# A change to a kernel

A Trainium2 kernel in raw Bass. Each change is traced through the code before it is run; then its result is given, and at the end why.

## The inputs

From the reference program:

~~~python
kernel_name = 'mk_hybrid_d1_jaxref_r8_27fb6d'
~~~

The reference program's inputs, by name, type and shape:

~~~text
L0_attn_a_hidden_states: float32 [2, 512, 512]
L0_attn_a_in_proj_w: float32 [18560, 512]
L0_attn_a_conv_w: float32 [10240, 1, 4]
L0_attn_a_conv_b: float32 [10240]
L0_attn_a_dt_bias: float32 [128]
L0_attn_a_A_log: float32 [128]
L0_attn_a_D: float32 [128]
L0_attn_a_norm_w: float32 [8192]
L0_attn_a_out_proj_w: float32 [512, 8192]
L0_attn_b_weight: float32 [512, 512]
L0_attn_b_mask: int32 [512, 512]
L0_ffn_gate_w: float32 [16, 512]
L0_ffn_w_gate_up: float32 [16, 256, 512]
L0_ffn_w_down: float32 [16, 512, 128]
L0_ffn_shared_w_gate_up: float32 [1024, 512]
L0_ffn_shared_w_down: float32 [512, 512]
~~~

## The kernel

This version passes the check below. Parts that the changes do not touch are left out, as marked.

~~~python
import concourse.bass as bass
from concourse import mybir
from contextlib import ExitStack
TOK, HID = 1024, 512
BATCH = 2
SEQ = TOK // BATCH
HEADS, HD, STATE, GROUPS = 128, 64, 128, 8
DIN = HEADS * HD
GW = DIN // GROUPS
GH = HEADS // GROUPS
TAPS = 4
EPS = 1e-5
P = 128
TT = TOK // P
CH = SEQ // P
KT = HID // P
XT = GW // P
CONV = 2 + XT
EXPERTS, SHARED = 16, 4
BLOCKS = EXPERTS + SHARED
def hybrid_layer(nc, x_d, wconv_d, wgate_d, wout_d, wdt_d, cpar_d, gpar_d, dtb_d, alog_d,
                 wsp_d, mask_d, wr_d, wffn_d, out_d, heads_scratch, rows_scratch):
    f32, f32r, bf16 = mybir.dt.float32, mybir.dt.float32r, mybir.dt.bfloat16
    i32, u32 = mybir.dt.int32, mybir.dt.uint32
    ALU = mybir.AluOpType
    ACT = mybir.ActivationFunctionType
    AX = mybir.AxisListType.X
    ctx = ExitStack()
    with ctx:
        def sb(name, shape, dt=f32):
            return ctx.enter_context(nc.sbuf_tensor(name, shape, dt))
        def sem(name):
            return ctx.enter_context(nc.semaphore(name))
        X = sb("X", [P, TT, HID])
        xh = sb("xh", [P, KT, TOK], f32r)
        xl = sb("xl", [P, KT, TOK], f32r)
        NRAW = 4
        raw = sb("raw", [P, NRAW, HID])
        wh = sb("wh", [P, 10, HID], f32r)
        wl = sb("wl", [P, 10, HID], f32r)
        ah = sb("ah", [P, 2, 4, P], f32r)
        al = sb("al", [P, 2, 4, P], f32r)
        cv = sb("cv", [P, 4, SEQ])
        BT = sb("BT", [P, TOK])
        CT = sb("CT", [P, TOK])
        Bt = sb("Bt", [P, TT, P])
        G = sb("G", [P, TT, P])
        Y = sb("Y", [P, TT, GW])
        xs = sb("xs", [P, 2, CH, P])
        xd = sb("xd", [P, CH - 1, P])
        L = sb("L", [P, 4, SEQ])
        S = sb("S", [P, 2, CH - 1, P])
        yo = sb("yo", [P, CH - 1, P])
        gt = sb("gt", [P, 2, HID])
        junk = sb("junk", [P, 2, HID], bf16)
        hp = sb("hp", [P, TT, 5, GH])
        rows = sb("rows", [P, TOK], bf16)
        cpar = sb("cpar", [P, CONV, TAPS + 1])
        gpar = sb("gpar", [P, XT + GH])
        ident = sb("ident", [P, P])
        pick_last = sb("pick_last", [P, P])
# ... lines 62 to 91 left out
        bank = [ctx.enter_context(nc.psum_tensor(f"bank{n}", [P, HID], f32)) for n in range(8)]
        TR, LB, DG, SO = 3, (4, 5), 6, 7
        def b4(n):
            return bank[n][:, :].rearrange("p (a b) -> p a b", a=4)
        Yf = Y[:, :, :].rearrange("p a b -> p (a b)")
        HPW = TT * 5 * GH
# ... lines 98 to 122 left out
        NCONV, NGATE = CONV * BATCH, 2 * TT
        NBIG = NCONV + NGATE + TT
        UNITS = XT * BATCH
        PIECES = CONV + 2 * KT + XT
        per = {}
        def counted(name, n):
            s = sem(name)
            per[name] = (s, n)
            return name
        w_hi = counted("w_hi", PIECES)
        w_lo = counted("w_lo", PIECES - XT)
        wo_lo = counted("wo_lo", XT)
        big_mm = counted("big_mm", NBIG)
        res_ok = counted("res_ok", TT)
        tap0 = counted("tap0", NCONV)
        taps = counted("taps", NCONV * 3)
        conv_th = counted("conv_th", NCONV)
        conv_1p = counted("conv_1p", NCONV)
        conv_ok = counted("conv_ok", NCONV)
        tr_mm = counted("tr_mm", 2 + 2 + UNITS + 2 * TT)
        tr_act = counted("tr_act", 2 + UNITS)
        g_ok = counted("g_ok", 2)
        row_mm = counted("row_mm", 2 * UNITS)
        decay_ok = counted("decay_ok", 2 * UNITS)
        lg_ok = counted("lg_ok", 2 * UNITS)
        xs_ok = counted("xs_ok", UNITS)
        xd_ok = counted("xd_ok", UNITS)
        st_mm = counted("st_mm", UNITS)
        s_step = counted("s_step", 2 * UNITS)
        s_ok = counted("s_ok", UNITS)
        off_mm = counted("off_mm", UNITS)
        off_ok = counted("off_ok", UNITS)
        diag_mm = counted("diag_mm", UNITS)
        ydiag_ok = counted("ydiag_ok", UNITS)
        y_ok = counted("y_ok", UNITS)
        gate_th = counted("gate_th", NGATE)
        gate_ok = counted("gate_ok", NGATE)
        y_gated = counted("y_gated", NGATE)
# ... lines 161 to 168 left out
        cpar_in, gpar_in, hp_in, rows_in = sem("cpar_in"), sem("gpar_in"), sem("hp_in"), sem("rows_in")
        f_hi = counted("f_hi", 6)
        f_lo = counted("f_lo", 6)
# ... lines 172 to 177 left out
        a_lo = counted("a_lo", 4)
# ... lines 179 to 186 left out
        FIT = BLOCKS // 2
        def inc(instr, name, n=1):
            instr.then_inc(per[name][0], n)
        def now(eng, name, i, n):
            eng.wait_ge(per[name][0], per[name][1] * (i + 1) + n)
        def before(eng, name, i, n):
            eng.wait_ge(per[name][0], per[name][1] * i + n)
        def credit(eng, names):
            for name in names:
                eng.sem_inc(per[name][0], per[name][1])
        def phase_end(eng, n):
            eng.drain().then_inc(phase, 1)
            eng.wait_ge(phase, 4 * n)
        W_SLOT = [0, 1, 2, 3, 4, 5, 6, 7, 8, 9, 2, 3, 4, 5, 0, 1, 8, 9, 2, 3, 4, 5, 6, 7, 8, 9]
        W_LAST = ([2 * p + 2 for p in range(CONV)] + [NCONV + TT] * KT + [NCONV + 2 * TT] * KT + [NBIG] * XT)
        W_TICK = [0, 0] + [2 * p - 3 for p in range(2, CONV)] + [16, 16, 17, 18, 20, 21, 22, 23] \
            + [28, 29, 30, 31, 32, 33, 36, 36]
        def earlier(slots, p):
            for q in range(p - 1, -1, -1):
                if slots[q] == slots[p]:
                    return q, False
            for q in range(len(slots) - 1, p - 1, -1):
                if slots[q] == slots[p]:
                    return q, True
        def w_slot_free(eng, i, p):
            q, prev = earlier(W_SLOT, p)
            (before if prev else now)(eng, big_mm, i, W_LAST[q])
        R_SLOT = [p % NRAW for p in range(PIECES)]
        R_COUNT = [R_SLOT.count(n) for n in range(NRAW)]
        def raw_arrived(eng, i, p):
            n = R_SLOT[p]
            eng.wait_ge(raw_in[n], (i * R_COUNT[n] + R_SLOT[:p + 1].count(n)) * 16)
        def piece_split(eng, i, p, wait=now):
            if p < PIECES - XT:
                wait(eng, w_lo, i, p + 1)
            else:
                wait(eng, wo_lo, i, p - (PIECES - XT) + 1)
        def big_bank(k):
            return k % 3
        def big_bank_free(eng, i, k):
            q, wait = (k - 3, now) if k >= 3 else (max(q for q in range(NBIG) if q % 3 == k), before)
            if q < NCONV:
                wait(eng, taps, i, 3 * q + 3)
            elif q < NCONV + NGATE:
                wait(eng, gate_ok, i, q - NCONV + 1)
            else:
                wait(eng, res_ok, i, q - NCONV - NGATE + 1)
        TR_ORDER = ["B0", "B1", "G0", "G1"] + [f"x{u}" for u in range(UNITS)] \
            + [f"y{t}.{m}" for t in range(TT) for m in range(2)]
        def tr_done(eng, i, what):
            now(eng, tr_mm, i, TR_ORDER.index(what) + 1)
        def tr_bank_free(eng, i, what):
            n = TR_ORDER.index(what)
            last, wait = (TR_ORDER[n - 1], now) if n else (TR_ORDER[-1], before)
            if last[0] == "B":
                wait(eng, tr_act, i, int(last[1]) + 1)
            elif last[0] == "G":
                wait(eng, g_ok, i, int(last[1]) + 1)
            elif last[0] == "x":
                wait(eng, tr_act, i, 2 + int(last[1:]) + 1)
            else:
                t, m = map(int, last[1:].split("."))
                wait(eng, y_lo, i, 2 * t + m + 1)
        T_B, T_G, T_X, A_, B_, C_, D_ = 3, 6, 8, 9, 10, 11, 11
        def unit(u):
            return u // 2, u % 2
        NORM_AT = NCONV + NGATE + 2
        def y_evac(k):
            first = NCONV + NGATE
            if k == first - 3:
                return [(0, 0)]
            if k == first - 1:
                return [(0, 1)]
            t = k - first
            return [(t, 0), (t, 1)] if 1 <= t < TT else []
        def conv_unit(k):
            return k // 2, k % 2
        def gate_unit(k):
            return (k - NCONV) // TT, (k - NCONV) % TT
        PH_LN0, PH_PREP, PH_MIXER, PH_LN1, PH_FFN1, PH_LN2, PH_SP, PH_LN3, PH_FFN2 = range(1, 10)
        PREP = dict(scan=21, tokc=29, diff=30, tables=31, cend=30, act=38)
        FFN_ORDER = [("gu", 0, 0), ("gu", 0, 1), ("dn", 0, 0), ("gu", 1, 0), ("dn", 0, 1), ("gu", 1, 1),
                     ("dn", 1, 0), ("dn", 1, 1)]
        DN_LAST = (TT, 2 * TT)
        A_LAST = (4, 8, 12, 16)
        def dn_index(a, t):
            return a * TT + t
        block = ctx.enter_context(nc.Block())
        @block.sync
        def _(sp):
            xv = x_d.rearrange("(t p) h -> p t h", p=P)
            for n in range(4):
                sp.dma_start(X[:, 2 * n:2 * n + 2, :], xv[:, 2 * n:2 * n + 2, :]).then_inc(x_in[n], 16)
            sp.dma_start(raw[:, 3, :], wdt_d).then_inc(dtw_in, 16)
            sp.dma_start(dtb[:, :], dtb_d).then_inc(par_in, 16)
            sp.dma_start(alog[:, :], alog_d).then_inc(par_in, 16)
            sp.dma_start(rraw[:, :, :], wr_d).then_inc(rt_in, 16)
            sp.wait_ge(dve_self, 1)
            with sp.Fori(0, GROUPS) as i:
                before(sp, conv_ok, i, NCONV)
                sp.dma_start(cpar[:, :, :], cpar_d[i]).then_inc(cpar_in, 16)
                before(sp, wo_lo, i, XT)
                before(sp, ydiag_ok, i, UNITS)
                sp.dma_start(gpar[:, :], gpar_d[i]).then_inc(gpar_in, 16)
                for p in range(PIECES):
                    q, prev = earlier(R_SLOT, p)
                    piece_split(sp, i, q, before if prev else now)
                    if p < CONV:
                        src = wconv_d[i, p]
                    elif p < CONV + 2 * KT:
                        src = wgate_d[i, p - CONV]
                    else:
                        src = wout_d[i, p - CONV - 2 * KT]
                    sp.dma_start(raw[:, R_SLOT[p], :], src).then_inc(raw_in[R_SLOT[p]], 16)
            now(sp, w_lo, GROUPS - 1, PIECES - XT)
            now(sp, wo_lo, GROUPS - 1, XT)
            for run in range(2):
                if run == 0:
                    sp.wait_ge(phase, 4 * PH_MIXER)
                    sp.dma_start(wsp, wsp_d.rearrange("k p n -> p k n")).then_inc(sp_in, 16)
                    sp.dma_start(mski, mask_d.rearrange("k p n -> p k n")).then_inc(spm_in, 16)
                with sp.Fori(run * FIT, run * FIT + FIT) as i:
                    for p in range(6):
                        if p < NRAW:
                            before(sp, f_lo, i, {0: 5, 1: 6, 2: 3, 3: 4}[p])
                        else:
                            now(sp, f_lo, i, p - NRAW + 1)
                        sp.dma_start(raw[:, p % NRAW, :], wffn_d[(i - run * FIT) * 6 + p]).then_inc(
                            fraw_in[p % NRAW], 16)
            sp.wait_ge(phase, 4 * PH_FFN2)
            sp.dma_start(out_d.rearrange("(t p) h -> p t h", p=P), X[:, :, :]).then_inc(out_done, 16)
            sp.wait_ge(out_done, 16)
        def fraw_arrived(eng, i, p):
            eng.wait_ge(fraw_in[p % NRAW], 16 * (i * (2 if p % NRAW < 2 else 1) + (2 if p >= NRAW else 1)))
        @block.gpsimd
        def _(pool):
            credit(pool, (w_lo, conv_1p, conv_ok, xd_ok, y_ok, y_gated, f_lo, a_lo))
            steps = [0]
            def step(instr):
                steps[0] += 1
                instr.then_inc(pool_self, 1)
                pool.wait_ge(pool_self, steps[0])
            step(pool.memset(ident[:, :], 0.0))
# ... lines 330 to 353 left out
            step(pool.memset(comb[:, EXPERTS:BLOCKS, :], 0.5))
            pool.sem_inc(const_ok, 1)
            phase_end(pool, PH_LN0)
            phase_end(pool, PH_PREP)
            with pool.Fori(0, GROUPS) as i:
                for k in range(NBIG + 4):
                    for p in range(PIECES - XT):
                        if W_TICK[p] == k:
                            now(pool, w_hi, i, p + 1)
                            inc(pool.tensor_tensor(wl[:, W_SLOT[p], :], raw[:, R_SLOT[p], :],
                                                   wh[:, W_SLOT[p], :], ALU.subtract), w_lo)
                    u = k - (D_ + 1)
                    if 0 <= u < UNITS:
                        pair, b = unit(u)
                        now(pool, ydiag_ok, i, u + 1)
                        now(pool, off_ok, i, u + 1)
                        dst = Y[:, b * CH + 1:(b + 1) * CH, pair * P:(pair + 1) * P]
                        inc(pool.tensor_tensor(dst, dst, yo[:, :, :], ALU.add), y_ok)
                    kc = k - 1
                    if 0 <= kc < NCONV:
                        tile, b = conv_unit(kc)
                        dst = cv[:, kc % 4, :] if tile >= 2 else (BT, CT)[tile][:, b * SEQ:(b + 1) * SEQ]
                        now(pool, conv_th, i, kc + 1)
                        inc(pool.tensor_scalar(gt[:, kc % 2, :], gt[:, kc % 2, :], 1.0, None, ALU.add), conv_1p)
                        now(pool, conv_1p, i, kc + 1)
                        inc(pool.tensor_tensor(dst, dst, gt[:, kc % 2, :], ALU.mult), conv_ok)
                    u = k - (B_ - 1)
                    if 0 <= u < UNITS:
                        pair, b = unit(u)
                        if u == 0:
                            pool.wait_ge(hp_in, 16 * (i + 1))
                        now(pool, xs_ok, i, u + 1)
                        if u:
                            now(pool, st_mm, i, u)
                        else:
                            before(pool, st_mm, i, UNITS)
                        inc(pool.tensor_tensor(
                            xd[:, :, :].rearrange("p c (h d) -> p c h d", d=HD),
                            xs[:, u % 2, 0:CH - 1, :].rearrange("p c (h d) -> p c h d", d=HD),
                            hp[:, b * CH:b * CH + CH - 1, 3, 2 * pair:2 * pair + 2].unsqueeze(3)
                            .to_broadcast([P, CH - 1, 2, HD]), ALU.mult), xd_ok)
                    kg = k - 1
                    if NCONV <= kg < NCONV + NGATE:
                        half, t = gate_unit(kg)
                        n = kg - NCONV
                        now(pool, gate_ok, i, n + 1)
                        now(pool, y_ok, i, UNITS // 2 * (half + 1))
                        dst = Y[:, t, half * HID:(half + 1) * HID]
                        inc(pool.tensor_tensor(dst, dst, gt[:, n % 2, :], ALU.mult), y_gated)
            phase_end(pool, PH_MIXER)
            phase_end(pool, PH_LN1)
# ... lines 405 to 410 left out
                    def w_part(p):
                        now(pool, f_hi, i, p + 1)
                        inc(pool.tensor_tensor(wl[:, p, :], raw[:, p % NRAW, :], wh[:, p, :],
                                               ALU.subtract), f_lo)
                    def a_part(j):
                        now(pool, a_hi, i, j + 1)
                        inc(pool.tensor_tensor(al[:, j % 2, :, :].rearrange("p a b -> p (a b)"),
                                               gt[:, j % 2, :],
                                               ah[:, j % 2, :, :].rearrange("p a b -> p (a b)"),
                                               ALU.subtract), a_lo)
# ... lines 421 to 429 left out
        def _(act):
            credit(act, (w_hi, tap0, conv_th, tr_act, g_ok, decay_ok, gate_th, sq_ok, nrm_sd, y_hi, f_hi, f_th, a_hi))
            steps = [0]
            def step(instr):
                steps[0] += 1
                instr.then_inc(act_step, 1)
                return steps[0]
            def layer_norm(n):
                act.wait_ge(ln_mv, TT * (n + 1))
                nc.scalar.activation(sd8[:, :], mv[:, :, 1], ACT.Sqrt, bias=eps_c[:, 0:1]).then_inc(ln_sd, 1)
                for t in range(TT):
                    act.wait_ge(ln_tr, n * TT + t + 1)
                    nc.scalar.activation(xh[:, :, t * P:(t + 1) * P], b4(t), ACT.Copy).then_inc(ln_hi, 1)
            act.wait_ge(const_ok, 1)
            layer_norm(0)
            act.wait_ge(dtw_in, 16)
            nc.scalar.activation(wh[:, 0, :], raw[:, 3, :], ACT.Copy).then_inc(act_step, 1)
            steps[0] += 1
            act.wait_ge(par_in, 32)
# ... lines 449 to 480 left out
            with act.Fori(0, GROUPS) as i:
                before(act, off_ok, i, UNITS)
                before(act, xd_ok, i, UNITS)
                before(act, decay_ok, i, 2 * UNITS)
                act.dma_start(hp[:, :, :, :].rearrange("p a b c -> p (a b c)"),
                              heads_scratch[i]).then_inc(hp_in, 16)
                before(act, row_mm, i, 2 * UNITS)
                act.dma_start(rows[0:3 * GH, :], rows_scratch[i]).then_inc(rows_in, 16)
                for k in range(NBIG + 4):
                    for p in range(PIECES):
                        if W_TICK[p] == k:
                            raw_arrived(act, i, p)
                            w_slot_free(act, i, p)
                            kt = p - (PIECES - XT)
                            if kt == 0:
                                act.wait_ge(gpar_in, 16 * (i + 1))
                            scale = gpar[:, kt:kt + 1] if kt >= 0 else 1.0
                            inc(nc.scalar.activation(wh[:, W_SLOT[p], :], raw[:, R_SLOT[p], :], ACT.Copy,
                                                     scale=scale), w_hi)
                    if k - T_G in (1, 2):
                        b = k - T_G - 1
                        tr_done(act, i, f"G{b}")
                        if b == 0:
                            before(act, lg_ok, i, 2 * UNITS)
                        inc(nc.scalar.activation(G[:, b * CH:(b + 1) * CH, :], b4(TR), ACT.Copy,
                                                 scale=0.25), g_ok)
                    if k - T_B in (1, 2):
                        b = k - T_B - 1
# ... lines 509 to 514 left out
                    if 0 <= u < UNITS:
                        pair, b = unit(u)
                        tr_done(act, i, f"x{u}")
                        if u == 0:
                            before(act, tr_mm, i, len(TR_ORDER))
                            before(act, sq_ok, i, NGATE)
                        inc(nc.scalar.activation(Y[:, b * CH:(b + 1) * CH, pair * P:(pair + 1) * P], b4(TR),
                                                 ACT.Copy, scale=0.5), tr_act)
                    if k < NCONV:
                        tile, b = conv_unit(k)
                        if k == 0:
                            act.wait_ge(cpar_in, 16 * (i + 1))
                        now(act, big_mm, i, k + 1)
                        if tile >= 2 and k - 4 < 4:
                            before(act, tr_mm, i, TR_ORDER.index(f"x{UNITS - 4 + k - 4}") + 1)
                        elif tile >= 2:
                            tr_done(act, i, f"x{k - 8}")
                        elif tile == 0:
                            before(act, tr_mm, i, 4)
                        else:
                            before(act, off_mm, i, UNITS)
                        dst = cv[:, k % 4, :] if tile >= 2 else (BT, CT)[tile][:, b * SEQ:(b + 1) * SEQ]
                        inc(nc.scalar.activation(dst, bank[big_bank(k)][:, :], ACT.Identity,
                                                 scale=cpar[:, tile, TAPS - 1:TAPS],
                                                 bias=cpar[:, tile, TAPS:TAPS + 1]), tap0)
                    kc = k - 1
                    if 0 <= kc < NCONV:
                        tile, b = conv_unit(kc)
                        src = cv[:, kc % 4, :] if tile >= 2 else (BT, CT)[tile][:, b * SEQ:(b + 1) * SEQ]
                        now(act, taps, i, 3 * kc + 3)
                        if kc >= 2:
                            now(act, conv_ok, i, kc - 1)
                        else:
                            before(act, y_gated, i, NGATE)
                        inc(nc.scalar.activation(gt[:, kc % 2, :], src, ACT.Tanh, scale=0.5), conv_th)
                    u = k - A_
                    if 0 <= u < UNITS:
                        pair, b = unit(u)
                        for h in range(2):
                            n = 2 * u + h
                            if n == 0:
                                act.wait_ge(hp_in, 16 * (i + 1))
                            now(act, row_mm, i, n + 1)
                            if u >= 2:
# ... lines 559 to 561 left out
                            for c in range(CH):
                                last = nc.scalar.activation(
                                    L[:, n % 4, c * P:(c + 1) * P], bank[LB[h]][:, c * P:(c + 1) * P], ACT.Exp,
                                    bias=hp[:, b * CH + c, 0, 2 * pair + h:2 * pair + h + 1])
                            inc(last, decay_ok)
                    if NCONV <= k < NCONV + NGATE:
                        n = k - NCONV
                        now(act, big_mm, i, k + 1)
                        if n >= 2:
                            now(act, y_gated, i, n - 1)
                        else:
                            now(act, conv_ok, i, NCONV)
                        inc(nc.scalar.activation(gt[:, n % 2, :], bank[big_bank(k)][:, :], ACT.Tanh,
                                                 scale=0.5), gate_th)
                    ks = k - 2
                    if NCONV <= ks < NCONV + NGATE:
                        half, t = gate_unit(ks)
                        n = ks - NCONV
                        now(act, y_gated, i, n + 1)
                        if n == 0:
                            before(act, ss_ok, i, 1)
# ... lines 583 to 603 left out
            for run in range(2):
                if run == 0:
                    act.wait_ge(sp_ok, 1)
                    for kt in range(KT):
                        nc.scalar.activation(wh[:, 6 + kt, :], wsp[:, kt, :], ACT.Copy).then_inc(sp_ok, 1)
                else:
                    layer_norm(2)
# ... lines 611 to 617 left out
                    def w_part(p):
                        fraw_arrived(act, i, p)
                        e, kind = divmod(p, 3)
                        if kind < 2:
                            before(act, u_mm, i, 2 * e + 2)
                        else:
                            before(act, dn_mm, i, DN_LAST[e])
                        inc(nc.scalar.activation(wh[:, p, :], raw[:, p % NRAW, :], ACT.Copy), f_hi)
# ... lines 626 to 643 left out
                        w_part(p)
                    for j in range(1, 4):
                        hidden(j)
                phase_end(act, PH_FFN1 if run == 0 else PH_FFN2)
        @block.vector
        def _(dve):
            credit(dve, (wo_lo, taps, lg_ok, xs_ok, s_step, s_ok, off_ok, ydiag_ok, gate_ok,
                         ss_ok, nrm_ok, y_lo, res_ok, f_hg, f_h, dn_acc, c_ok))
            steps = [0]
            def step(instr):
                steps[0] += 1
                instr.then_inc(dve_self, 1)
                dve.wait_ge(dve_self, steps[0])
                return steps[0]
            TS, STT, TTn = nc.vector.tensor_scalar, nc.vector.scalar_tensor_tensor, nc.vector.tensor_tensor
            def layer_norm(n):
                for t in range(TT):
# ... lines 661 to 669 left out
                def lo(t):
                    dve.wait_ge(ln_hi, n * TT + t + 1)
                    TTn(xl[:, :, t * P:(t + 1) * P], b4(t), xh[:, :, t * P:(t + 1) * P],
                        ALU.subtract).then_inc(ln_lo, 1)
                for t in range(TT):
                    if t >= 2:
# ... lines 676 to 726 left out
            step(TS(hp_all[:, :, :, 2, :].rearrange("p g t h -> p (g t) h"),
                    hp_all[:, :, :, 2, :].rearrange("p g t h -> p (g t) h"), 0.5, None, ALU.mult))
            assert steps[0] == PREP["tables"], steps
            phase_end(dve, PH_PREP)
            with dve.Fori(0, GROUPS) as i:
                for k in range(NBIG + 4):
                    for p in range(PIECES - XT, PIECES):
                        if W_TICK[p] == k:
                            kt = p - (PIECES - XT)
                            now(dve, w_hi, i, p + 1)
                            inc(STT(wl[:, W_SLOT[p], :], raw[:, R_SLOT[p], :], gpar[:, kt:kt + 1],
                                    wh[:, W_SLOT[p], :], ALU.mult, ALU.subtract), wo_lo)
                    u = k - B_
                    if 0 <= u < UNITS:
                        pair, b = unit(u)
                        now(dve, st_mm, i, u + 1)
                        if u >= 2:
                            now(dve, off_mm, i, u - 1)
# ... lines 745 to 756 left out
                    if k < NCONV:
                        tile, b = conv_unit(k)
                        dst = cv[:, k % 4, :] if tile >= 2 else (BT, CT)[tile][:, b * SEQ:(b + 1) * SEQ]
                        now(dve, tap0, i, k + 1)
                        for s in range(1, TAPS):
                            if s > 1:
                                now(dve, taps, i, 3 * k + s - 1)
                            last = STT(dst[:, s:SEQ], bank[big_bank(k)][:, 0:SEQ - s],
                                       cpar[:, tile, TAPS - 1 - s:TAPS - s], dst[:, s:SEQ], ALU.mult, ALU.add)
                            inc(last, taps)
                    u = k - (B_ - 1)
                    if 0 <= u < UNITS:
                        pair, b = unit(u)
                        now(dve, tr_act, i, 2 + u + 1)
                        if u == 0:
                            dve.wait_ge(hp_in, 16 * (i + 1))
                        if u >= 2:
                            now(dve, diag_mm, i, u - 1)
                            now(dve, xd_ok, i, u - 1)
                        else:
                            before(dve, diag_mm, i, UNITS - 1 + u)
                            before(dve, xd_ok, i, UNITS - 1 + u)
                        inc(TTn(xs[:, u % 2, :, :].rearrange("p c (h d) -> p c h d", d=HD),
                                Y[:, b * CH:(b + 1) * CH, pair * P:(pair + 1) * P]
                                .rearrange("p c (h d) -> p c h d", d=HD),
                                hp[:, b * CH:(b + 1) * CH, 1, 2 * pair:2 * pair + 2].unsqueeze(3)
                                .to_broadcast([P, CH, 2, HD]), ALU.mult), xs_ok)
                    u = k - C_
                    if 0 <= u < UNITS:
                        pair, b = unit(u)
                        now(dve, off_mm, i, u + 1)
                        if u:
                            now(dve, y_ok, i, u)
                        else:
                            before(dve, y_ok, i, UNITS)
                        so = bank[SO][:, 0:(CH - 1) * P].rearrange("p (c h d) -> p c h d", c=CH - 1, d=HD)
                        inc(TTn(yo[:, :, :].rearrange("p c (h d) -> p c h d", d=HD), so,
                                hp[:, b * CH + 1:(b + 1) * CH, 2, 2 * pair:2 * pair + 2].unsqueeze(3)
                                .to_broadcast([P, CH - 1, 2, HD]), ALU.mult), off_ok)
                        now(dve, diag_mm, i, u + 1)
                        if u == 0:
                            dve.wait_ge(gpar_in, 16 * (i + 1))
                        for h in range(2):
                            hs = slice(pair * P + h * HD, pair * P + (h + 1) * HD)
# ... lines 801 to 840 left out
            for run in range(2):
                if run == 0:
# ... lines 843 to 852 left out
                    TTn(wv, wv, mon[:, :, :].rearrange("p k n -> p (k n)").unsqueeze(2)
                        .to_broadcast([P, KT * HID // 32, 32]), ALU.mult).then_inc(sp_ok, 1)
                    for kt in range(KT):
                        dve.wait_ge(sp_ok, 2 + kt)
# ... lines 857 to 873 left out
                TTn(pr[:, :, :], lg, r8[:, :].unsqueeze(2).to_broadcast([P, TT, EXPERTS]),
                    ALU.subtract).then_inc(rt_dve, 1)
                dve.wait_ge(rt_dve, run * 3 + 3)
                step(nc.vector.tensor_reduce(r8[:, :], pr[:, :, :], axis=AX, op=ALU.add))
# ... lines 878 to 925 left out
        def _(pe):
            mm = nc.tensor.matmul
            credit(pe, (big_mm, tr_mm, row_mm, st_mm, off_mm, diag_mm, out_half, g_mm, u_mm, dn_mm))
            def three(out, hi, lo, w_hi_, w_lo_, first, last, data_left):
                pairs = ((hi, w_hi_), (hi, w_lo_), (lo, w_hi_)) if data_left else \
                    ((w_hi_, hi), (w_hi_, lo), (w_lo_, hi))
                for n, (l, r) in enumerate(pairs):
                    got = mm(out, l, r, start=first and n == 0, stop=last and n == 2)
                return got
            def layer_norm(n):
                for t in range(TT):
                    pe.wait_ge(ln_xn, n * TT + t + 1)
                    for kt in range(KT):
                        last = nc.tensor.transpose(b4(t)[:, kt, :], gt[:, t % 2, kt * P:(kt + 1) * P],
                                                   ident[:, :])
                    last.then_inc(ln_tr, 1)
# ... lines 942 to 961 left out
            with pe.Fori(0, GROUPS) as i:
                def y_transpose(t, m):
                    now(pe, y_gated, i, TT * m + t + 1)
                    tr_bank_free(pe, i, f"y{t}.{m}")
                    for j in range(4):
                        col = m * HID + j * P
                        last = nc.tensor.transpose(b4(TR)[:, j, :], Y[:, t, col:col + P], ident[:, :])
                    inc(last, tr_mm)
                for k in range(NBIG):
# ... lines 971 to 1007 left out
                    if 0 <= u < UNITS:
                        pair, b = unit(u)
                        now(pe, xd_ok, i, u + 1)
                        if u >= 2:
                            now(pe, off_ok, i, u - 1)
                        elif u == 1:
                            now(pe, s_ok, i, 1)
                        else:
                            before(pe, off_ok, i, UNITS)
                            now(pe, tr_act, i, 2)
                        for c in range(CH - 1):
                            last = mm(b4(SO)[:, c, :], Bt[:, b * CH + c, :], xd[:, c, :], start=True, stop=True)
                        inc(last, st_mm)
                    if k - T_B in (0, 1):
                        b = k - T_B
                        now(pe, conv_ok, i, b + 1)
                        tr_bank_free(pe, i, f"B{b}")
                        for c in range(CH):
                            t = b * CH + c
                            last = nc.tensor.transpose(b4(TR)[:, c, :], BT[:, t * P:(t + 1) * P], ident[:, :])
                        inc(last, tr_mm)
                    if k - T_G in (0, 1):
                        b = k - T_G
                        now(pe, conv_ok, i, 2 + b + 1)
                        tr_bank_free(pe, i, f"G{b}")
                        for c in range(CH):
                            t = b * CH + c
                            last = mm(b4(TR)[:, c, :], BT[:, t * P:(t + 1) * P], CT[:, t * P:(t + 1) * P],
                                      start=True, stop=True)
                        inc(last, tr_mm)
                    u = k - T_X
                    if 0 <= u < UNITS:
                        now(pe, conv_ok, i, 4 + u + 1)
                        tr_bank_free(pe, i, f"x{u}")
                        for c in range(CH):
                            last = nc.tensor.transpose(b4(TR)[:, c, :], cv[:, u % 4, c * P:(c + 1) * P],
                                                       ident[:, :])
                        inc(last, tr_mm)
                    u = k - A_
                    if 0 <= u < UNITS:
                        pair, b = unit(u)
                        if u == 0:
                            pe.wait_ge(rows_in, 16 * (i + 1))
# ... lines 1051 to 1061 left out
                    if 0 <= u < UNITS:
# ... lines 1063 to 1073 left out
                        if u:
                            now(pe, ydiag_ok, i, u)
                        else:
                            before(pe, ydiag_ok, i, UNITS)
                        for h in range(2):
                            for c in range(CH):
                                last = mm(b4(DG)[:, c, h * HD:(h + 1) * HD],
                                          L[:, (2 * u + h) % 4, c * P:(c + 1) * P],
                                          xs[:, u % 2, c, h * HD:(h + 1) * HD], start=True, stop=True)
                        inc(last, diag_mm)
                    if k == NCONV + NGATE - 4:
                        y_transpose(0, 0)
                    if k == NCONV + NGATE - 2:
                        y_transpose(0, 1)
            phase_end(pe, PH_MIXER)
            layer_norm(1)
            phase_end(pe, PH_LN1)
            for run in range(2):
                if run == 0:
                    pe.wait_ge(dve_self, PREP["tables"] + 2)
                    mm(bank[7][:, 0:KT * HID // 32], blocks32[:, :], msum[:, :, :].rearrange("p k n -> p (k n)"),
                       start=True, stop=True).then_inc(pe_step, 1)
                    pe.wait_ge(dve_self, PREP["tables"] + 5)
                else:
# ... lines 1098 to 1148 left out
def kernel(**inputs):
# ... lines 1150 to 1153 left out
    def contraction_first(w):
        return w.T.reshape(w.shape[1] // P, P, w.shape[0]).transpose(1, 0, 2)
# ... lines 1156 to 1160 left out
    def by_group(b, c, xx):
        tail = b.shape[1:]
        return np.concatenate([b.reshape(GROUPS, 1, P, *tail), c.reshape(GROUPS, 1, P, *tail),
                               xx.reshape(GROUPS, XT, P, *tail)], axis=1)
# ... lines 1165 to 1174 left out
    gpar = np.concatenate([norm, dres], axis=2)
# ... lines 1176 to 1190 left out
    aps = [nc.dram_tensor(k + "_d", v.shape, mybir.dt.from_np(v.dtype), kind="ExternalInput").ap()
           for k, v in arrays.items()]
    out = nc.dram_tensor("out", (TOK, HID), mybir.dt.float32, kind="ExternalOutput").ap()
    heads = nc.dram_tensor("heads_scratch", (GROUPS, P, TT * 5 * GH), mybir.dt.float32, kind="Internal").ap()
    rows = nc.dram_tensor("rows_scratch", (GROUPS, 3 * GH, TOK), mybir.dt.bfloat16, kind="Internal").ap()
# ... lines 1196 to 1199 left out
~~~

## The check

Each version is built for the chip and then run in the instruction-level simulator with its race detector on. The run must end, and the outputs must be finite and agree with the reference within bounds. A version can fail by a data race, a semaphore race, a deadlock, NaN or inf, wrong values, a read of memory that it has not written, or a refusal by the build. The simulator fills memory that was never written with NaN and refuses most reads of bytes that still belong to an earlier tile. The race detector takes semaphore waits and drains, with what follows from them, as order. Queue order serves between TensorE's matmuls and transposes, except in the row-tile case below; on another engine it does not order a compute instruction's write after an earlier compute instruction's read, whatever the distance. It also counts as data races, when nothing orders them, two engines on one PSUM bank and 32-partition quadrant, reads included; two matmuls from different row tiles of one tiling mode into one bank and quadrant; and two Pool instructions in which different Q7 cores both read or both write the same 16 partitions, the cores being counted from each operand's start partition. A wait on an engine's compute instruction covers its earlier compute instructions. Most reads of SBUF or PSUM bytes last written under another tensor's name are refused, padding included.

## Change 1, to the kernel above

~~~diff
--- before.py
+++ after.py
@@ -137,8 +137,10 @@
         tap0 = counted("tap0", NCONV)
         taps = counted("taps", NCONV * 3)
         conv_th = counted("conv_th", NCONV)
-        conv_1p = counted("conv_1p", NCONV)
-        conv_ok = counted("conv_ok", NCONV)
+        EARLY = 9
+        conv_early = counted("conv_early", EARLY)
+        conv_1p = counted("conv_1p", NCONV - EARLY)
+        conv_late = counted("conv_late", NCONV - EARLY)
         tr_mm = counted("tr_mm", 2 + 2 + UNITS + 2 * TT)
         tr_act = counted("tr_act", 2 + UNITS)
         g_ok = counted("g_ok", 2)
@@ -247,6 +249,11 @@
             else:
                 t, m = map(int, last[1:].split("."))
                 wait(eng, y_lo, i, 2 * t + m + 1)
+        def conv_done(eng, i, n):
+            if n <= EARLY:
+                now(eng, conv_early, i, n)
+            else:
+                now(eng, conv_late, i, n - EARLY)
         T_B, T_G, T_X, A_, B_, C_, D_ = 3, 6, 8, 9, 10, 11, 11
         def unit(u):
             return u // 2, u % 2
@@ -283,7 +290,7 @@
             sp.dma_start(rraw[:, :, :], wr_d).then_inc(rt_in, 16)
             sp.wait_ge(dve_self, 1)
             with sp.Fori(0, GROUPS) as i:
-                before(sp, conv_ok, i, NCONV)
+                before(sp, taps, i, 3 * NCONV)
                 sp.dma_start(cpar[:, :, :], cpar_d[i]).then_inc(cpar_in, 16)
                 before(sp, wo_lo, i, XT)
                 before(sp, ydiag_ok, i, UNITS)
@@ -320,7 +327,7 @@
             eng.wait_ge(fraw_in[p % NRAW], 16 * (i * (2 if p % NRAW < 2 else 1) + (2 if p >= NRAW else 1)))
         @block.gpsimd
         def _(pool):
-            credit(pool, (w_lo, conv_1p, conv_ok, xd_ok, y_ok, y_gated, f_lo, a_lo))
+            credit(pool, (w_lo, conv_1p, conv_late, xd_ok, y_ok, y_gated, f_lo, a_lo))
             steps = [0]
             def step(instr):
                 steps[0] += 1
@@ -357,6 +364,21 @@
             phase_end(pool, PH_PREP)
             with pool.Fori(0, GROUPS) as i:
                 for k in range(NBIG + 4):
+                    u = k - (B_ - 1)
+                    if 0 <= u < UNITS:
+                        pair, b = unit(u)
+                        if u == 0:
+                            pool.wait_ge(hp_in, 16 * (i + 1))
+                        now(pool, xs_ok, i, u + 1)
+                        if u:
+                            now(pool, st_mm, i, u)
+                        else:
+                            before(pool, st_mm, i, UNITS)
+                        inc(pool.tensor_tensor(
+                            xd[:, :, :].rearrange("p c (h d) -> p c h d", d=HD),
+                            xs[:, u % 2, 0:CH - 1, :].rearrange("p c (h d) -> p c h d", d=HD),
+                            hp[:, b * CH:b * CH + CH - 1, 3, 2 * pair:2 * pair + 2].unsqueeze(3)
+                            .to_broadcast([P, CH - 1, 2, HD]), ALU.mult), xd_ok)
                     for p in range(PIECES - XT):
                         if W_TICK[p] == k:
                             now(pool, w_hi, i, p + 1)
@@ -370,28 +392,12 @@
                         dst = Y[:, b * CH + 1:(b + 1) * CH, pair * P:(pair + 1) * P]
                         inc(pool.tensor_tensor(dst, dst, yo[:, :, :], ALU.add), y_ok)
                     kc = k - 1
-                    if 0 <= kc < NCONV:
-                        tile, b = conv_unit(kc)
-                        dst = cv[:, kc % 4, :] if tile >= 2 else (BT, CT)[tile][:, b * SEQ:(b + 1) * SEQ]
+                    if EARLY <= kc < NCONV:
                         now(pool, conv_th, i, kc + 1)
                         inc(pool.tensor_scalar(gt[:, kc % 2, :], gt[:, kc % 2, :], 1.0, None, ALU.add), conv_1p)
-                        now(pool, conv_1p, i, kc + 1)
-                        inc(pool.tensor_tensor(dst, dst, gt[:, kc % 2, :], ALU.mult), conv_ok)
-                    u = k - (B_ - 1)
-                    if 0 <= u < UNITS:
-                        pair, b = unit(u)
-                        if u == 0:
-                            pool.wait_ge(hp_in, 16 * (i + 1))
-                        now(pool, xs_ok, i, u + 1)
-                        if u:
-                            now(pool, st_mm, i, u)
-                        else:
-                            before(pool, st_mm, i, UNITS)
-                        inc(pool.tensor_tensor(
-                            xd[:, :, :].rearrange("p c (h d) -> p c h d", d=HD),
-                            xs[:, u % 2, 0:CH - 1, :].rearrange("p c (h d) -> p c h d", d=HD),
-                            hp[:, b * CH:b * CH + CH - 1, 3, 2 * pair:2 * pair + 2].unsqueeze(3)
-                            .to_broadcast([P, CH - 1, 2, HD]), ALU.mult), xd_ok)
+                        now(pool, conv_1p, i, kc - EARLY + 1)
+                        inc(pool.tensor_tensor(cv[:, kc % 4, :], cv[:, kc % 4, :], gt[:, kc % 2, :],
+                                               ALU.mult), conv_late)
                     kg = k - 1
                     if NCONV <= kg < NCONV + NGATE:
                         half, t = gate_unit(kg)
@@ -487,16 +493,6 @@
                 before(act, row_mm, i, 2 * UNITS)
                 act.dma_start(rows[0:3 * GH, :], rows_scratch[i]).then_inc(rows_in, 16)
                 for k in range(NBIG + 4):
-                    for p in range(PIECES):
-                        if W_TICK[p] == k:
-                            raw_arrived(act, i, p)
-                            w_slot_free(act, i, p)
-                            kt = p - (PIECES - XT)
-                            if kt == 0:
-                                act.wait_ge(gpar_in, 16 * (i + 1))
-                            scale = gpar[:, kt:kt + 1] if kt >= 0 else 1.0
-                            inc(nc.scalar.activation(wh[:, W_SLOT[p], :], raw[:, R_SLOT[p], :], ACT.Copy,
-                                                     scale=scale), w_hi)
                     if k - T_G in (1, 2):
                         b = k - T_G - 1
                         tr_done(act, i, f"G{b}")
@@ -520,6 +516,16 @@
                             before(act, sq_ok, i, NGATE)
                         inc(nc.scalar.activation(Y[:, b * CH:(b + 1) * CH, pair * P:(pair + 1) * P], b4(TR),
                                                  ACT.Copy, scale=0.5), tr_act)
+                    for p in range(PIECES):
+                        if W_TICK[p] == k:
+                            raw_arrived(act, i, p)
+                            w_slot_free(act, i, p)
+                            kt = p - (PIECES - XT)
+                            if kt == 0:
+                                act.wait_ge(gpar_in, 16 * (i + 1))
+                            scale = gpar[:, kt:kt + 1] if kt >= 0 else 1.0
+                            inc(nc.scalar.activation(wh[:, W_SLOT[p], :], raw[:, R_SLOT[p], :], ACT.Copy,
+                                                     scale=scale), w_hi)
                     if k < NCONV:
                         tile, b = conv_unit(k)
                         if k == 0:
@@ -543,7 +549,7 @@
                         src = cv[:, kc % 4, :] if tile >= 2 else (BT, CT)[tile][:, b * SEQ:(b + 1) * SEQ]
                         now(act, taps, i, 3 * kc + 3)
                         if kc >= 2:
-                            now(act, conv_ok, i, kc - 1)
+                            conv_done(act, i, kc - 1)
                         else:
                             before(act, y_gated, i, NGATE)
                         inc(nc.scalar.activation(gt[:, kc % 2, :], src, ACT.Tanh, scale=0.5), conv_th)
@@ -570,7 +576,7 @@
                         if n >= 2:
                             now(act, y_gated, i, n - 1)
                         else:
-                            now(act, conv_ok, i, NCONV)
+                            conv_done(act, i, NCONV)
                         inc(nc.scalar.activation(gt[:, n % 2, :], bank[big_bank(k)][:, :], ACT.Tanh,
                                                  scale=0.5), gate_th)
                     ks = k - 2
@@ -647,7 +653,7 @@
                 phase_end(act, PH_FFN1 if run == 0 else PH_FFN2)
         @block.vector
         def _(dve):
-            credit(dve, (wo_lo, taps, lg_ok, xs_ok, s_step, s_ok, off_ok, ydiag_ok, gate_ok,
+            credit(dve, (wo_lo, taps, conv_early, lg_ok, xs_ok, s_step, s_ok, off_ok, ydiag_ok, gate_ok,
                          ss_ok, nrm_ok, y_lo, res_ok, f_hg, f_h, dn_acc, c_ok))
             steps = [0]
             def step(instr):
@@ -730,6 +736,23 @@
             phase_end(dve, PH_PREP)
             with dve.Fori(0, GROUPS) as i:
                 for k in range(NBIG + 4):
+                    u = k - (B_ - 1)
+                    if 0 <= u < UNITS:
+                        pair, b = unit(u)
+                        now(dve, tr_act, i, 2 + u + 1)
+                        if u == 0:
+                            dve.wait_ge(hp_in, 16 * (i + 1))
+                        if u >= 2:
+                            now(dve, diag_mm, i, u - 1)
+                            now(dve, xd_ok, i, u - 1)
+                        else:
+                            before(dve, diag_mm, i, UNITS - 1 + u)
+                            before(dve, xd_ok, i, UNITS - 1 + u)
+                        inc(TTn(xs[:, u % 2, :, :].rearrange("p c (h d) -> p c h d", d=HD),
+                                Y[:, b * CH:(b + 1) * CH, pair * P:(pair + 1) * P]
+                                .rearrange("p c (h d) -> p c h d", d=HD),
+                                hp[:, b * CH:(b + 1) * CH, 1, 2 * pair:2 * pair + 2].unsqueeze(3)
+                                .to_broadcast([P, CH, 2, HD]), ALU.mult), xs_ok)
                     for p in range(PIECES - XT, PIECES):
                         if W_TICK[p] == k:
                             kt = p - (PIECES - XT)
@@ -764,23 +787,12 @@
                             last = STT(dst[:, s:SEQ], bank[big_bank(k)][:, 0:SEQ - s],
                                        cpar[:, tile, TAPS - 1 - s:TAPS - s], dst[:, s:SEQ], ALU.mult, ALU.add)
                             inc(last, taps)
-                    u = k - (B_ - 1)
-                    if 0 <= u < UNITS:
-                        pair, b = unit(u)
-                        now(dve, tr_act, i, 2 + u + 1)
-                        if u == 0:
-                            dve.wait_ge(hp_in, 16 * (i + 1))
-                        if u >= 2:
-                            now(dve, diag_mm, i, u - 1)
-                            now(dve, xd_ok, i, u - 1)
-                        else:
-                            before(dve, diag_mm, i, UNITS - 1 + u)
-                            before(dve, xd_ok, i, UNITS - 1 + u)
-                        inc(TTn(xs[:, u % 2, :, :].rearrange("p c (h d) -> p c h d", d=HD),
-                                Y[:, b * CH:(b + 1) * CH, pair * P:(pair + 1) * P]
-                                .rearrange("p c (h d) -> p c h d", d=HD),
-                                hp[:, b * CH:(b + 1) * CH, 1, 2 * pair:2 * pair + 2].unsqueeze(3)
-                                .to_broadcast([P, CH, 2, HD]), ALU.mult), xs_ok)
+                    kc = k - 1
+                    if 0 <= kc < EARLY:
+                        tile, b = conv_unit(kc)
+                        dst = cv[:, kc % 4, :] if tile >= 2 else (BT, CT)[tile][:, b * SEQ:(b + 1) * SEQ]
+                        now(dve, conv_th, i, kc + 1)
+                        inc(STT(dst, gt[:, kc % 2, :], 1.0, dst, ALU.add, ALU.mult), conv_early)
                     u = k - C_
                     if 0 <= u < UNITS:
                         pair, b = unit(u)
@@ -1020,7 +1032,7 @@
                         inc(last, st_mm)
                     if k - T_B in (0, 1):
                         b = k - T_B
-                        now(pe, conv_ok, i, b + 1)
+                        conv_done(pe, i, b + 1)
                         tr_bank_free(pe, i, f"B{b}")
                         for c in range(CH):
                             t = b * CH + c
@@ -1028,7 +1040,7 @@
                         inc(last, tr_mm)
                     if k - T_G in (0, 1):
                         b = k - T_G
-                        now(pe, conv_ok, i, 2 + b + 1)
+                        conv_done(pe, i, 2 + b + 1)
                         tr_bank_free(pe, i, f"G{b}")
                         for c in range(CH):
                             t = b * CH + c
@@ -1037,7 +1049,7 @@
                         inc(last, tr_mm)
                     u = k - T_X
                     if 0 <= u < UNITS:
-                        now(pe, conv_ok, i, 4 + u + 1)
+                        conv_done(pe, i, 4 + u + 1)
                         tr_bank_free(pe, i, f"x{u}")
                         for c in range(CH):
                             last = nc.tensor.transpose(b4(TR)[:, c, :], cv[:, u % 4, c * P:(c + 1) * P],
~~~

### Trace

1. The hunks, in order.
- Semaphores: `conv_ok` (20 per group) becomes `conv_early` (9) and `conv_late` (11); `conv_1p` shrinks to 11.
- `conv_done(eng, i, n)` picks the semaphore by n.
- SP: the `cpar` reload waits `taps` instead of `conv_ok`.
- Pool: credit names change; `xd` moves to the top of the tick; the conv multiply keeps only kc 9..19.
- ACT: the weight pieces (`wh`, `w_hi`) move after the G, B and x evacuations; two waits use `conv_done`.
- DVE: credits `conv_early`; `xs` moves from after the taps to the top of the tick; a fused multiply is added for kc 0..8, touching `gt` and `BT`/`CT`/`cv`.
- PE: three waits use `conv_done`.

2. Constants: GW = 1024, XT = 8, CONV = 10, NCONV = 20, NGATE = 16, NBIG = 44, UNITS = 16, CH = 4, PIECES = 26.
Conv units 0..8 go to DVE (tiles 0 to 3 and half of tile 4) and 9..19 to Pool. All Pool units have tile >= 2, so writing `cv[:, kc % 4, :]` directly is right.

3. Do the counts fit? The credit gives `conv_early` 9 and each group adds 9; `conv_late` and `conv_1p` get 11 and 11.
`conv_done(9)` waits for unit 8, and `conv_done(10)` waits `conv_late` 1, which is unit 9. For kc = 10 the Tanh waits `conv_done(9)`, so unit 8 has left `gt[0]`. For kc = 11 it waits for unit 9. The gate waits `conv_done(20)`, which is `conv_late` 11, covering units 18 and 19. PE x5 waits `conv_done(10)`, exactly its unit. The counts close.

4. Can the new DVE multiply read stale taps on its own queue? The Trainium skill's VectorE page says its DRAIN does not make a same-engine read-after-write safe.
The path is `inc(last, taps)` for kc, then ACT `now(act, taps, i, 3 * kc + 3)`, then Tanh with `conv_th`, then DVE `now(dve, conv_th, i, kc + 1)`. That orders the taps, and the Tanh's read of `dst`, before the write. The formula (gt + 1) * dst equals the old pair of instructions, and its operands are fp32 in SBUF. This closes.

5. Does `cpar` get overwritten too early? Its readers are ACT's tap0 activation and the DVE taps. Each tap group follows `now(dve, tap0, i, k + 1)`, so 60 tap increments cover both. For i = 0 the wait for 60 is met by the credit; for i = 1 it needs 120, meaning all of group 0. This closes.

6. ACT pieces after the x evacuation: can PE starve? Piece p for tiles 2..9 is at tick 2p - 3 and is first used by matmul 2p. Gate half 0 has ticks 16..18 for use at 20, and half 1 has 20..23 for use at 28. x evacuations wait for PE work of the preceding tick, which needs only earlier pieces. The output pieces at ticks 28..36 come after the last x evacuation. No cycle here.

7. Pool `xd` first: at tick k it handles u = k - 9 and waits for xs(u) and for st(u - 1) of PE tick k. That PE st needs xd(u - 1) from the preceding Pool tick. The Pool pieces behind it are not needed by PE in the same tick. By itself this closes, if DVE and PE advance.

8. DVE `xs` first. At tick 11, u = 2, so `now(dve, diag_mm, i, u - 1)` waits for diag(0), because `xs[:, u % 2]` is reused. PE issues diag in the block of C_ = 11, so diag(0) is in PE tick 11. DVE is therefore waiting at the top of tick 11 on the end of PE tick 11. What in PE tick 11 needs DVE work of tick 11 that now stands behind this wait?

9. The block now behind is `u = k - B_`: S steps for unit 1 at tick 11, starting at `now(dve, st_mm, i, u + 1)`. The rest is left out. It must read the st result out of bank SO into S before `s_ok`. In the old order this block, then the taps, preceded xs(2).

10. PE tick 11 runs st(1), at u = k - 10, by `mm(b4(SO)[:, c, :], Bt..., xd...)` for c = 0..2. Its wait is `elif u == 1: now(pe, s_ok, i, 1)`, that is S of unit 0 done. It does not wait for off(0). For u = 2 it waits `off_ok` 1, off(0) evacuated.
The off product uses the same bytes: DVE evacuates `bank[SO][:, 0:(CH - 1) * P]`. So SO carries st0, st1, off0, st2, off1 in that order: off(0) before st(1) would leave st(1) overwriting it with no wait on `off_ok` 1.

11. Hence off(0) is issued after st(1), and it may write SO only once DVE has read st(1) there, that is after S of unit 1. The off matmul and its wait are in lines left out, but the old kernel passes, so an ordering on S of unit 1 must exist there.

12. Does off(0) precede diag(0) on PE? C_ and D_ are both 11. DVE's C_ block waits `off_mm` and then `diag_mm`. After diag the PE tick holds only the y transposes, so off stands in a left-out part before diag or in a later tick. DVE consumes off(u) in tick C_ + u, as it consumes st(u) in tick B_ + u alongside PE, which points to PE tick 11 before diag(0). A later tick is not excluded by the printed lines, but fits C_ poorly.

13. With that placement the cycle is: DVE xs(2) waits for diag(0); diag(0) stands on PE's in-order queue behind off(0); off(0) waits for S of unit 1; S of unit 1 stands behind xs(2) on DVE. The credits do not help, because `now(diag_mm, i, 1)` needs 17 in group 0 while the credit gives 16. In the old order S(1) came first and released off(0).

14. The other early xs trips: tick 9 (u = 0) and tick 10 (u = 1) use `before(dve, diag_mm, ...)`, met by credit. `tr_act` 3 comes from x0, PE tick 8, and ACT's evacuation ahead of its tick-9 tap0. Those trips pass, so the stop comes at tick 11 of the first group.

15. Weighing: the split counts, the fused multiply, the `cpar` reload and the piece order close. The xs move puts a wait on PE's same-tick diag ahead of the S evacuation that PE's same-tick off needs. This would be met on every schedule in group 0. The reservation is the hidden place of the off matmul. The forecast is a hang.

Verdict before the run: it deadlocks (chance of passing: 17 in 100).

### Result

The version deadlocked.

~~~text
DeadlockException: Deadlock detected!
simulate(): machine quiescent with 21 timeline(s) still parked — deadlock:
  Core 0: DVE waits for PE, PE waits for DVE.
  The program has branches, so an instruction said to be still to come may never run.
  Core 0: DVE is stuck at I-2823 (EventSemaphore, just before kernel.py:751): diag_mm (Sem145) is 16 and must be >= 17. PE I-4612 (Matmult, kernel.py:1092) would add 1, but comes 11 instructions after I-4600, where PE is stuck; 15 more instructions would add to it.
  Core 0: PE is stuck at I-4600 (Matmult, kernel.py:1082): s_ok (Sem142) is 17 and must be >= 18. DVE I-2797 (TensorScalarPtr, kernel.py:776) adds 1 on 
~~~

## Trying a fix

Steps 8 to 13 found it. DVE's xs(2) wants `diag_mm` 17 and sees 16; PE, stuck 11 instructions before that diag, wants `s_ok` 18 and sees 17. S of unit 1 stands behind xs(2). The S block must come first; the taps may stay behind.

~~~diff
--- before.py
+++ after.py
@@ -737,21 +737,4 @@
             with dve.Fori(0, GROUPS) as i:
                 for k in range(NBIG + 4):
-                    u = k - (B_ - 1)
-                    if 0 <= u < UNITS:
-                        pair, b = unit(u)
-                        now(dve, tr_act, i, 2 + u + 1)
-                        if u == 0:
-                            dve.wait_ge(hp_in, 16 * (i + 1))
-                        if u >= 2:
-                            now(dve, diag_mm, i, u - 1)
-                            now(dve, xd_ok, i, u - 1)
-                        else:
-                            before(dve, diag_mm, i, UNITS - 1 + u)
-                            before(dve, xd_ok, i, UNITS - 1 + u)
-                        inc(TTn(xs[:, u % 2, :, :].rearrange("p c (h d) -> p c h d", d=HD),
-                                Y[:, b * CH:(b + 1) * CH, pair * P:(pair + 1) * P]
-                                .rearrange("p c (h d) -> p c h d", d=HD),
-                                hp[:, b * CH:(b + 1) * CH, 1, 2 * pair:2 * pair + 2].unsqueeze(3)
-                                .to_broadcast([P, CH, 2, HD]), ALU.mult), xs_ok)
                     for p in range(PIECES - XT, PIECES):
                         if W_TICK[p] == k:
@@ -778,4 +761,21 @@
                                            so[:, c, hs], ALU.mult, ALU.add)
                             inc(last, s_step if c < CH - 2 else s_ok)
+                    u = k - (B_ - 1)
+                    if 0 <= u < UNITS:
+                        pair, b = unit(u)
+                        now(dve, tr_act, i, 2 + u + 1)
+                        if u == 0:
+                            dve.wait_ge(hp_in, 16 * (i + 1))
+                        if u >= 2:
+                            now(dve, diag_mm, i, u - 1)
+                            now(dve, xd_ok, i, u - 1)
+                        else:
+                            before(dve, diag_mm, i, UNITS - 1 + u)
+                            before(dve, xd_ok, i, UNITS - 1 + u)
+                        inc(TTn(xs[:, u % 2, :, :].rearrange("p c (h d) -> p c h d", d=HD),
+                                Y[:, b * CH:(b + 1) * CH, pair * P:(pair + 1) * P]
+                                .rearrange("p c (h d) -> p c h d", d=HD),
+                                hp[:, b * CH:(b + 1) * CH, 1, 2 * pair:2 * pair + 2].unsqueeze(3)
+                                .to_broadcast([P, CH, 2, HD]), ALU.mult), xs_ok)
                     if k < NCONV:
                         tile, b = conv_unit(k)
~~~

S of unit 1 now precedes xs(2), so PE can pass off(0) and reach diag(0). The taps of tick 11 stay behind xs(2), but PE's tick-11 big matmul needs only the taps of unit 8, and x3 only conv unit 7. The remaining risk is a left-out wait that wants same-tick taps, or a race in the fused multiply that the early stop hid. Both look small. Chance of passing: 85 in 100.

The patched version passed the check.

The pass confirms that `xs` behind the S block and ahead of the taps ends the deadlock; the patched version was not run on a chip. The patch cures the fault and gives up only the place of `xs` at the very top of DVE's tick. Pool's `xd` stays first. More `xs` slots would be another place to mend. The other hunks passed together and were not tested alone. Speed was not timed.

## Why change 1 failed

A wait may not precede, on its in-order queue, the work that its own release needs; this comes from the message and the code. Before the change, the `u = k - B_` block stood ahead of `xs` in DVE's tick, which protected these lines. A chip would hang too (not run): the Trainium skill's hang page names unsatisfiable semaphore waits as a cause, and its PSUM page makes VectorE's queue strict FIFO.

The trace in hindsight. Step 8 decided it by asking what PE's tick 11 needs from DVE behind `xs(2)`, and step 13 closed the cycle. Both hold. Steps 9, 11, 12 and 13 rested on left-out lines: the S block's body, and the place and wait of the off matmul. The ticks that steps 8 and 10 give PE's diag and st blocks rest on left-out indices too. The message settles the essential doubt, since PE waits in front of diag(0) for S of unit 1. That the stuck matmul is off(0) stays likely. Step 14's place for ACT's x evacuation also rests on a left-out index; DVE's reaching the wait for diag(0) agrees with it. The patched version bears out step 13's remark that S(1) first releases PE.

To carry over. When a block moves earlier on an in-order queue, take each of its waits and check whether the awaited engine, before it can release that wait, needs work that now stands behind the wait. If so, put that work first; where the wait guards the reuse of a buffer, more slots can also serve.
